# First layer-norm statistics split between VectorE and ScalarE; one-off PSUM evacuations moved to ScalarE; mask construction moved after the tridiagonalisation

A Trainium2 kernel in raw Bass, reviewed for correctness before it was run.

## The reference

~~~python
import numpy as np
import jax
import jax.numpy as jnp
def _softmax(x, axis=-1):
    return jax.nn.softmax(x, axis=axis)
def _gelu(x):
    return jax.nn.gelu(x, approximate=True)
def _silu(x):
    return jax.nn.silu(x)
def _sigmoid(x):
    return jax.nn.sigmoid(x)
def _layernorm(x, axis=-1, eps=1e-05):
    m = jnp.mean(x, axis=axis, keepdims=True)
    v = jnp.var(x, axis=axis, keepdims=True)
    return (x - m) / jnp.sqrt(v + eps)
def _scatter_add(tgt, idx, src, axis=0):
    return tgt.at[idx].add(src)
def _segment_sum(src, seg, n):
    return jax.ops.segment_sum(src, seg, n)
kernel_name = 'mk_adj_preln_d4_adj_r2_028454'
def setup_inputs(seed: int=0):
    np.random.seed(seed)
    _w = jnp.asarray
    def _rec_inputs():
        import jax
        import jax.numpy as jnp
        _gk = jax.random.key(seed)
        x = -0.000125 + 0.9999 * jax.random.normal(jax.random.fold_in(_gk, 1), (64, 128, 128), jnp.float32)
        _a = jax.random.bernoulli(jax.random.fold_in(_gk, 2), 0.03125, (128, 128))
        _a = jnp.logical_or(_a, jnp.swapaxes(_a, -1, -2))
        _a = jnp.logical_or(_a, jnp.eye(128, dtype=bool))
        _af = _a.astype(jnp.float32)
        _af = _af * jax.random.uniform(jax.random.fold_in(_gk, 3), (128, 128), jnp.float32, 0.05, 0.000488281)
        adj = _af
        return (x, adj)
    x, adj = _rec_inputs()
    def _L0_gnn_setup():
        import jax, jax.numpy as jnp
        import numpy as np
        B, T, D, H = (64, 1024, 128, 128)
        MAX_SKIP = 4
        def _lstm_last(Wih, Whh, bih, bhh, xs):
            N, _, Hd = xs.shape
            bias = bih + bhh
            def step(carry, x_t):
                h, c = carry
                g = x_t @ Wih.T + h @ Whh.T + bias
                i, f, gg, o = jnp.split(g, 4, axis=-1)
                c = jax.nn.sigmoid(f) * c + jax.nn.sigmoid(i) * jnp.tanh(gg)
                h = jax.nn.sigmoid(o) * jnp.tanh(c)
                return ((h, c), None)
            init = (jnp.zeros((N, Hd), xs.dtype), jnp.zeros((N, Hd), xs.dtype))
            (h_last, _), _ = jax.lax.scan(step, init, jnp.swapaxes(xs, 0, 1))
            return h_last
        key = jax.random.key(seed)
        ks = jax.random.split(key, 8)
        s = 0.05
        x = jax.random.normal(ks[0], (B, T, D), jnp.float32)
        adj = jax.random.uniform(ks[1], (T, T), jnp.float32) / T
        Wg0 = jax.random.normal(ks[2], (D, H), jnp.float32) * s
        bg0 = jnp.zeros((H,), jnp.float32)
        Wg1 = jax.random.normal(ks[3], (H, H), jnp.float32) * s
        bg1 = jnp.zeros((H,), jnp.float32)
        Wih = jax.random.normal(ks[4], (MAX_SKIP, 4 * H, H), jnp.float32) * s
        Whh = jax.random.normal(ks[5], (MAX_SKIP, 4 * H, H), jnp.float32) * s
        bih = jax.random.normal(ks[6], (MAX_SKIP, 4 * H), jnp.float32) * s
        bhh = jax.random.normal(ks[7], (MAX_SKIP, 4 * H), jnp.float32) * s
        return dict(x=x, adj=adj, Wg0=Wg0, bg0=bg0, Wg1=Wg1, bg1=bg1, Wih=Wih, Whh=Whh, bih=bih, bhh=bhh)
    _L0_gnn_all = _L0_gnn_setup()
    _L0_gnn_in = {k: v for k, v in _L0_gnn_all.items() if k in ('Wg0', 'bg0', 'Wg1', 'bg1', 'Wih', 'Whh', 'bih', 'bhh')}
    del _L0_gnn_all
    def _L1_gnn_setup():
        import jax, jax.numpy as jnp
        import numpy as np
        ALPHA = 0.2
        key = jax.random.key(seed)
        k1, k2, k3, k4 = jax.random.split(key, 4)
        B, N, Fin, Fout = (8, 1024, 128, 128)
        h = jax.random.normal(k1, (B, N, Fin), dtype=jnp.float32)
        adj = jax.random.randint(k2, (N, N), 0, 2).astype(jnp.float32)
        adj = jnp.maximum(adj, jnp.eye(N, dtype=jnp.float32))
        def xavier(k, shape, gain=1.414):
            fan_in, fan_out = (shape[0], shape[1])
            a = gain * np.sqrt(6.0 / (fan_in + fan_out))
            return jax.random.uniform(k, shape, dtype=jnp.float32, minval=-a, maxval=a)
        W = xavier(k3, (Fin, Fout))
        a = xavier(k4, (2 * Fout, 1))
        return {'h': h, 'adj_matrix': adj, 'W': W, 'a': a}
    _L1_gnn_all = _L1_gnn_setup()
    _L1_gnn_in = {k: v for k, v in _L1_gnn_all.items() if k in ('W', 'a')}
    del _L1_gnn_all
    def _L2_gnn_setup():
        import jax, jax.numpy as jnp
        import numpy as np
        NEG = -1e+30
        key = jax.random.key(seed)
        ks = jax.random.split(key, 4)
        B, T, C = (4, 2048, 128)
        x = jax.random.normal(ks[0], (B, T, C), dtype=jnp.float32)
        adj_mask = jax.random.normal(ks[1], (T, T), dtype=jnp.float32)
        Wqkv = jax.random.normal(ks[2], (C, 3 * C), dtype=jnp.float32) * (1.0 / np.sqrt(C))
        Wo = jax.random.normal(ks[3], (C, C), dtype=jnp.float32) * (1.0 / np.sqrt(C))
        return {'x': x, 'adj_mask': adj_mask, 'Wqkv': Wqkv, 'Wo': Wo}
    _L2_gnn_all = _L2_gnn_setup()
    _L2_gnn_in = {k: v for k, v in _L2_gnn_all.items() if k in ('Wqkv', 'Wo')}
    del _L2_gnn_all
    def _L3_gnn_setup():
        import jax, jax.numpy as jnp
        import numpy as np
        B, N, D_IN, HID, D_OUT = (64, 512, 128, 128, 128)
        key = jax.random.key(seed)
        kf, ka, kw1, kw2 = jax.random.split(key, 4)
        features = jax.random.normal(kf, (B, N, D_IN), dtype=jnp.float32)
        A = jax.random.uniform(ka, (N, N), dtype=jnp.float32)
        A = 0.5 * (A + A.T)
        lim1 = float(np.sqrt(6.0 / (D_IN + HID)))
        lim2 = float(np.sqrt(6.0 / (HID + D_OUT)))
        W1 = jax.random.uniform(kw1, (D_IN, HID), minval=-lim1, maxval=lim1, dtype=jnp.float32)
        b1 = jnp.zeros((HID,), jnp.float32)
        W2 = jax.random.uniform(kw2, (HID, D_OUT), minval=-lim2, maxval=lim2, dtype=jnp.float32)
        b2 = jnp.zeros((D_OUT,), jnp.float32)
        return {'features': features, 'A': A, 'W1': W1, 'b1': b1, 'W2': W2, 'b2': b2}
    _L3_gnn_all = _L3_gnn_setup()
    _L3_gnn_in = {k: v for k, v in _L3_gnn_all.items() if k in ('W1', 'b1', 'W2', 'b2')}
    del _L3_gnn_all
    return {'x': x, 'adj': adj, 'L0_gnn_Wg0': _L0_gnn_in['Wg0'], 'L0_gnn_bg0': _L0_gnn_in['bg0'], 'L0_gnn_Wg1': _L0_gnn_in['Wg1'], 'L0_gnn_bg1': _L0_gnn_in['bg1'], 'L0_gnn_Wih': _L0_gnn_in['Wih'], 'L0_gnn_Whh': _L0_gnn_in['Whh'], 'L0_gnn_bih': _L0_gnn_in['bih'], 'L0_gnn_bhh': _L0_gnn_in['bhh'], 'L1_gnn_W': _L1_gnn_in['W'], 'L1_gnn_a': _L1_gnn_in['a'], 'L2_gnn_Wqkv': _L2_gnn_in['Wqkv'], 'L2_gnn_Wo': _L2_gnn_in['Wo'], 'L3_gnn_W1': _L3_gnn_in['W1'], 'L3_gnn_b1': _L3_gnn_in['b1'], 'L3_gnn_W2': _L3_gnn_in['W2'], 'L3_gnn_b2': _L3_gnn_in['b2']}
def reference(x, adj, L0_gnn_Wg0, L0_gnn_bg0, L0_gnn_Wg1, L0_gnn_bg1, L0_gnn_Wih, L0_gnn_Whh, L0_gnn_bih, L0_gnn_bhh, L1_gnn_W, L1_gnn_a, L2_gnn_Wqkv, L2_gnn_Wo, L3_gnn_W1, L3_gnn_b1, L3_gnn_W2, L3_gnn_b2):
    import jax
    import jax.numpy as jnp
    def _L0_gnn_ref(x, adj, Wg0, bg0, Wg1, bg1, Wih, Whh, bih, bhh):
        import jax, jax.numpy as jnp
        import numpy as np
        B, T, D, H = (64, 1024, 128, 128)
        MAX_SKIP = 4
        def _lstm_last(Wih, Whh, bih, bhh, xs):
            N, _, Hd = xs.shape
            bias = bih + bhh
            def step(carry, x_t):
                h, c = carry
                g = x_t @ Wih.T + h @ Whh.T + bias
                i, f, gg, o = jnp.split(g, 4, axis=-1)
                c = jax.nn.sigmoid(f) * c + jax.nn.sigmoid(i) * jnp.tanh(gg)
                h = jax.nn.sigmoid(o) * jnp.tanh(c)
                return ((h, c), None)
            init = (jnp.zeros((N, Hd), xs.dtype), jnp.zeros((N, Hd), xs.dtype))
            (h_last, _), _ = jax.lax.scan(step, init, jnp.swapaxes(xs, 0, 1))
            return h_last
        h = jax.nn.relu(jnp.einsum('ts,bsh->bth', adj, x @ Wg0 + bg0))
        h = jax.nn.relu(jnp.einsum('ts,bsh->bth', adj, h @ Wg1 + bg1))
        Bv, Tv, Hd = h.shape
        for p in range(1, MAX_SKIP + 1):
            nw = Tv // p
            wins = h[:, :nw * p, :].reshape(Bv * nw, p, Hd)
            last = _lstm_last(Wih[p - 1], Whh[p - 1], bih[p - 1], bhh[p - 1], wins)
            idx = jnp.arange(nw) * p + (p - 1)
            h = h.at[:, idx, :].set(last.reshape(Bv, nw, Hd))
        return h
    def _L1_gnn_ref(h, adj_matrix, W, a):
        import jax, jax.numpy as jnp
        import numpy as np
        ALPHA = 0.2
        Fout = W.shape[1]
        Wh = jnp.einsum('bnf,fo->bno', h, W)
        a1, a2 = (a[:Fout, 0], a[Fout:, 0])
        s1 = Wh @ a1
        s2 = Wh @ a2
        e = s1[:, :, None] + s2[:, None, :]
        e = jnp.where(e >= 0, e, ALPHA * e)
        e = jnp.where(adj_matrix[None] == 0, -jnp.inf, e)
        attention = jax.nn.softmax(e, axis=-1)
        h_prime = jnp.einsum('bij,bjo->bio', attention, Wh)
        return h_prime
    def _L2_gnn_ref(x, adj_mask, Wqkv, Wo):
        import jax, jax.numpy as jnp
        import numpy as np
        NEG = -1e+30
        B, T, C = x.shape
        qkv = x @ Wqkv
        q, k, v = jnp.split(qkv, 3, axis=-1)
        scale = 1.0 / jnp.sqrt(jnp.asarray(C, dtype=x.dtype))
        scores = jnp.einsum('btd,bsd->bts', q, k) * scale + adj_mask
        causal = jnp.tril(jnp.ones((T, T), dtype=bool))
        scores = jnp.where(causal, scores, NEG)
        attn = jax.nn.softmax(scores, axis=-1)
        y = jnp.einsum('bts,bsd->btd', attn, v)
        return y @ Wo
    def _L3_gnn_ref(features, A, W1, b1, W2, b2):
        import jax, jax.numpy as jnp
        import numpy as np
        B, N, D_IN, HID, D_OUT = (64, 512, 128, 128, 128)
        deg = jnp.sum(A, axis=0) + jnp.sum(A, axis=1) - jnp.diagonal(A)
        d_inv_sqrt = jnp.where(deg > 0, jax.lax.rsqrt(deg), 0.0)
        L = jnp.diag(deg) - A
        L_norm = d_inv_sqrt[:, None] * L * d_inv_sqrt[None, :]
        _, U = jnp.linalg.eigh(L_norm)
        agg = jnp.einsum('mn,bnd->bmd', U.T, features)
        h = jax.nn.relu(agg @ W1 + b1)
        out = h @ W2 + b2
        return jnp.einsum('nm,bmd->bnd', U, out)
    h = jnp.maximum(_layernorm(x, axis=-1), 0.0)
    x = x + _L0_gnn_ref(h, adj, L0_gnn_Wg0, L0_gnn_bg0, L0_gnn_Wg1, L0_gnn_bg1, L0_gnn_Wih, L0_gnn_Whh, L0_gnn_bih, L0_gnn_bhh)
    h = jnp.maximum(_layernorm(x, axis=-1), 0.0)
    x = x + _L1_gnn_ref(h, adj, L1_gnn_W, L1_gnn_a)
    h = jnp.maximum(_layernorm(x, axis=-1), 0.0)
    x = x + _L2_gnn_ref(h, adj, L2_gnn_Wqkv, L2_gnn_Wo)
    h = jnp.maximum(_layernorm(x, axis=-1), 0.0)
    x = x + _L3_gnn_ref(h, adj, L3_gnn_W1, L3_gnn_b1, L3_gnn_W2, L3_gnn_b2)
    return x
_drawn_inputs = setup_inputs
def setup_inputs(seed=0):
    import zlib
    import numpy as np
    out = dict(_drawn_inputs(seed))
    spreads = {'L0_gnn_bg0': (0.0, 0.8),
     'L0_gnn_bg1': (0.0, 0.8),
     'L3_gnn_b1': (0.0, 0.1),
     'L3_gnn_b2': (0.0, 0.1)}
    factors = {'L0_gnn_Wg0': 8.0,
     'L0_gnn_Wg1': 8.0,
     'L0_gnn_Wih': 8.0,
     'L0_gnn_Whh': 8.0,
     'L0_gnn_bih': 2.958,
     'L0_gnn_bhh': 2.958}
    for name, (base, spread) in spreads.items():
        noise = np.random.default_rng([zlib.crc32(name.encode()), seed]).standard_normal(out[name].shape)
        drawn = base * np.exp(spread * noise) if base else spread * noise
        out[name] = jnp.asarray(drawn.astype(out[name].dtype))
    for name, factor in factors.items():
        out[name] = (out[name] * factor).astype(out[name].dtype)
    return out
~~~

## The kernel before

This version passed the check below.

Parts that the change does not touch are left out, as marked.

~~~python
from contextlib import ExitStack
import numpy as np
import concourse.bass as bass
from concourse import mybir
F32 = mybir.dt.float32
BF16 = mybir.dt.bfloat16
U32 = mybir.dt.uint32
ALU = mybir.AluOpType
ACT = mybir.ActivationFunctionType
AX = mybir.AxisListType
P = 128
B = 64
D = 128
GB = 4
NG = B // GB
W4 = GB * D
SKIPS = 4
ALPHA = 0.2
NEG = -1e30
EPS = 1e-5
BATCH = {1: 4, 2: 8, 3: 8, 4: 16}
STEPS = P - 2
POINTS = (32, 64)
KB = 16
NB = P // 2 // KB
PACE = (3, 3)
def ds(a, n):
    return slice(a, a + n)
def v4(t, s, f):
# ... lines 30 to 39 left out
STATS_AT = 0
PRE_AT = 6
FINISH_AT = 8
GRAPH_AT = 10
LSTM_AT = GRAPH_AT + NG + 2
# ... lines 45 to 90 left out
UNITS = timetable()
PIECES_AT, GATES_AT, PRODUCT_AT, FINISH_UNIT_AT = {}, {}, {}, {}
# ... lines 93 to 99 left out
FIRST_MIXER_STEPS = max(STEPS, UNITS[-1].finish_at + 1)
HALVES = 2 * (NG + 1)
GAT_H, ATT_H = 0, HALVES + 2
N_HALVES = ATT_H + HALVES + 1
SLOTS = [("gat", k) for k in range(-1, NG + 1)] + [("root", 3)] + [("att", k) for k in range(-1, NG + 1)] + [("root", 4)]
# ... lines 105 to 121 left out
HIST_AFTER = max(j for j in range(len(SLOTS)) if needs(SLOTS[j]) <= block_ends()[NB - 1] + 2)
BLOCKS_AFTER = {}
for _n in range(len(POINTS) * NB):
    BLOCKS_AFTER.setdefault(slot_of_block(_n), []).append(_n)
def build(nc, A_, out_d):
    with ExitStack() as ctx:
        sb = lambda n, s, d=F32: ctx.enter_context(nc.sbuf_tensor(n, s, d))
        sem = lambda n: ctx.enter_context(nc.semaphore(n))
        sems = lambda names: [sem(n) for n in names.split()]
        bank = [ctx.enter_context(nc.psum_tensor(f"bank{i}", [P, 512], F32)) for i in range(8)]
        ident, ident2, low, upper, sup, ones, iota_f, limit_row = [sb(n, [P, P]) for n in "ident ident2 low upper sup ones iota_f limit_row".split()]
# ... lines 133 to 136 left out
        XI = [sb(f"XI{i}", [P, 5]) for i in range(2)]
        ST, GAM = sb("ST", [P, P, 5]), sb("GAM", [P, P])
        V = ST[:, :, 2]
# ... lines 140 to 151 left out
        minus, tiny, sq4 = sb("minus", [P, 2]), sb("tiny", [P, 2]), sb("sq4", [P, 2, 2])
        gq, msk, oneh, aF, aB, zf, zb, Z, Zn, sq, Y, U, UT = [sb(n, [P, P]) for n in "gq msk oneh aF aB zf zb Z Zn sq Y U UT".split()]
        en8, pc, qc, esg = sb("en8", [P, 8]), sb("pc", [P, 7]), sb("qc", [P, 7]), sb("esg", [P, 7])
        X, HT = sb("X", [P, B, D]), sb("HT", [P, NG, P, GB])
        adjT, wg0, wg1, w1T, w1, wo, l3w1, l3w2 = [sb(n, [P, P]) for n in "adjT wg0 wg1 w1T w1 wo l3w1 l3w2".split()]
        brow, bias0, bias1 = sb("brow", [1, 3, P]), sb("bias0", [P, P]), sb("bias1", [P, P])
        wih, whh = sb("wih", [P, SKIPS, 4, P]), sb("whh", [P, SKIPS, 4, P])
        bl, bias = sb("bl", [P, 2, SKIPS * 4]), sb("bias", [P, SKIPS * 4])
        avec, wa = sb("avec", [P, 2]), sb("wa", [P, 2])
        qkvT, mqk, wvo = sb("qkvT", [P, 3, P]), sb("mqk", [P, P]), sb("wvo", [P, P])
        l3b1, b2r, b2rep = sb("l3b1", [P, 1]), sb("b2r", [1, P]), sb("b2rep", [P, P])
        gmask, cmask = sb("gmask", [P, P]), sb("cmask", [P, P])
        stat = sb("stat", [P, B, 6])
        mean, var, dm, rootv, rstd, nbias = [sb(n, [P, B]) for n in "mean var dm rootv rstd nbias".split()]
        T = [[sb(f"T{i}{k}", [P, W4]) for k in range(6)] for i in range(2)]
        sm = [sb(f"sm{i}", [P, 16]) for i in range(2)]
        G = [sb(f"G{i}", [P, 4, 512]) for i in range(2)]
        C = [sb(f"C{i}", [P, 512]) for i in range(2)]
        H = [sb(f"H{i}", [P, 512]) for i in range(2)]
        HTf = HT[:, :, :, :].rearrange("p g t b -> p (g t b)")
        DL = [g[:, :, :].rearrange("p a b -> p (a b)") for g in G]
        PB = [HTf[:, ds(2304 * i, 2304)] for i in range(2)]
        prod = HTf[:, ds(4608, 2048)]
        c_adj, w_in = sems("c_adj w_in")
        x_in = [sem(f"x_in{k}") for k in range(4)]
        out_done = [sem("out_done0"), sem("out_done1")]
        s_pool, s_const, identb_ready = sems("s_pool s_const identb_ready")
        deg_ps, dinv_in, dinv_rt, dinv_rep, ln_r, ln_t = sems("deg_ps dinv_in dinv_rt dinv_rep ln_r ln_t")
        x_ready, a_ready, oh_ready, s_ready, gx_ready, sa_ready, root_ready, p_ready, k_ready, v3_ready, vr_ready, q_ready, wr_ready = sems(
            "x_ready a_ready oh_ready s_ready gx_ready sa_ready root_ready p_ready k_ready v3_ready vr_ready q_ready wr_ready")
        td_in, td_rep, wy_ps, wy_sb, wy_v = sems("td_in td_rep wy_ps wy_sb wy_v")
        m_ready, dl_ready, p_done, pr_ready, sgn_ready, sum_ps, hist_in, hist_ps = sems(
            "m_ready dl_ready p_done pr_ready sgn_ready sum_ps hist_in hist_ps")
        lam_rdy, lam_ps, nrm_in, nrm_rt, z_rdy, z_ps, y_rdy, u_ps, u_sb = sems("lam_rdy lam_ps nrm_in nrm_rt z_rdy z_ps y_rdy u_ps u_sb")
        ch_e, ch_r, ch_n, ch_p, tw_in, tw_done = sems("ch_e ch_r ch_n ch_p tw_in tw_done")
        stats_in, rstd_rt, ln_rdy, pre_pe, pre_sb = sems("stats_in rstd_rt ln_rdy pre_pe pre_sb")
        a_h, a_s0, a_u1, a_s1, a_b0, a_h1, a_s2, a_u2, a_s3, a_b1, a_out = [sem("a_" + n) for n in "h s0 u1 s1 b0 h1 s2 u2 s3 b1 out".split()]
        l_pe, l_act, l_ig, l_fc, l_c, l_t, l_h = [sem("l_" + n) for n in "pe act ig fc c t h".split()]
        st_T, st_x = sem("st_T"), sem("st_x")
        g_h, g_T, g_hT, g_w, g_wh, g_m, g_e, g_PT, g_pT, g_o, g_x = [sem("g_" + n) for n in "h T hT w wh m e PT pT o x".split()]
        q_h, q_T, q_hT, q_g, q_gT, q_s, q_v, q_vs, q_m, q_e, q_PT, q_pT, q_o, q_x = [sem("q_" + n) for n in "h T hT g gT s v vs m e PT pT o x".split()]
        r_h, r_s0, r_a, r_s1, r_hid, r_s2, r_o2, r_s3, r_out = [sem("r_" + n) for n in "h s0 a s1 hid s2 o2 s3 out".split()]
        blk = ctx.enter_context(nc.Block())
        def half4(t):
            return t[:, :].rearrange("p (b d) -> p b d", b=GB)
        def by_window(a, x):
            return a.rearrange("p (g w b) -> p g w b", g=x.gb // GB, b=GB)
        def at_place(x, place):
            return HT[:, ds(x.b0 // GB, x.gb // GB), place:place + (x.nw - 1) * x.p + 1:x.p, :]
        def gate_bank(k):
            return bank[2 + k % 5]
        @blk.sync
        def _(e):
            e.dma_start(adj[:, :], A_["adj"]).then_inc(c_adj, 16)
            for k in range(4):
                e.dma_start(X[:, ds(16 * k, 16), :], A_["x"][ds(16 * k, 16)].rearrange("b t d -> t b d")).then_inc(x_in[k], 16)
            for g in range(NG):
                e.wait_ge(r_out, g + 1)
                e.dma_start(out_d[ds(g * GB, GB)].rearrange("b t d -> t b d"), half4(T[g % 2][5])).then_inc(out_done[g % 2], 16)
            for s in out_done:
                e.wait_ge(s, 16 * NG // 2)
        @blk.gpsimd
        def _(e):
            e.memset(ones[:, :], 1.0).then_inc(s_pool, 1)
            e.memset(half[:, :], 0.5).then_inc(s_pool, 1)
            e.memset(minus[:, :], -0.5).then_inc(s_pool, 1)
            e.memset(tiny[:, :], 1e-30).then_inc(s_pool, 1)
            e.memset(neg_half[:, :], -0.5).then_inc(s_pool, 1)
            e.memset(ST[:, STEPS:P, :], 0.0).then_inc(s_pool, 1)
            e.memset(GAM[:, STEPS:P], 0.0).then_inc(s_pool, 1)
            e.iota(iota_f[:, :], pattern=[[1, P]], base=0, channel_multiplier=0, allow_small_or_imprecise_dtypes=True).then_inc(s_pool, 1)
            e.iota(limit[:, :], pattern=[[0, 1]], base=-P, channel_multiplier=2, allow_small_or_imprecise_dtypes=True).then_inc(s_pool, 1)
            e.iota(limit_row[:, :], pattern=[[2, P]], base=-P, channel_multiplier=0, allow_small_or_imprecise_dtypes=True).then_inc(s_pool, 1)
            e.iota(grid[:, :], pattern=[[1, POINTS[0]]], base=0, channel_multiplier=POINTS[0], allow_small_or_imprecise_dtypes=True).then_inc(s_pool, 1)
            e.wait_ge(s_pool, 11)
            for t, op, base, cm, st in ((ident, ALU.is_equal, 0, 1, -1), (low, ALU.is_gt, 0, 1, -1), (upper, ALU.is_gt, 0, -1, 1), (sup, ALU.is_equal, -1, -1, 1)):
                e.affine_select(out=t[:, :], in_=ones[:, :], compare_op=op, fill=0.0, base=base, pattern=[[st, P]], channel_multiplier=cm).then_inc(s_const, 1)
            e.wait_ge(s_const, 4)
            e.tensor_copy(out=identb[:, :], in_=ident[:, :]).then_inc(identb_ready, 1)
            e.tensor_copy(out=XI[0][:, 2:3], in_=ident[:, 1:2]).then_inc(oh_ready, 1)
            e.tensor_tensor(out=ident2[:, :], in0=ident[:, :], in1=ident[:, :], op=ALU.add).then_inc(s_const, 1)
            e.tensor_copy(out=low12[:, :, 0], in_=low[:, :]).then_inc(s_const, 1)
            e.tensor_tensor(out=low12[:, :, 1], in0=low[:, :], in1=low[:, :], op=ALU.add).then_inc(s_const, 1)
            e.wait_ge(dinv_in, 1)
            e.tensor_tensor(out=col["root"][:, :], in0=col["inv"][:, :], in1=half[:, :], op=ALU.pow).then_inc(dinv_rt, 1)
            e.wait_ge(dinv_rep, 1)
            for i in range(STEPS):
                e.wait_ge(sa_ready, i + 1)
                e.tensor_tensor(out=col["root"][:, :], in0=sa[:, 0:1], in1=neg_half[:, :], op=ALU.pow).then_inc(root_ready, 1)
                if i < STEPS - 1:
                    e.wait_ge(gx_ready, i)
                    e.wait_ge(p_ready, i)
                    e.tensor_copy(out=XI[(i + 1) % 2][:, 2:3], in_=ident[:, ds(i + 2, 1)]).then_inc(oh_ready, 1)
            for ps, f in enumerate(POINTS):
                def table(b):
# ... lines 247 to 251 left out
                    e.tensor_tensor(out=v4(DL[n % 2], KB, f), in0=M[:, 0:f].unsqueeze(1).unsqueeze(1).to_broadcast([P, KB, 2, f]),
                                    in1=d2[:, ds(b * KB, KB), :].unsqueeze(3).to_broadcast([P, KB, 2, f]), op=ALU.subtract).then_inc(dl_ready, 1)
                table(0)
                for b in range(NB):
# ... lines 256 to 269 left out
            TP = lambda o, a, b, op: e.tensor_tensor(out=o, in0=a, in1=b, op=op)
# ... lines 271 to 294 left out
        def _(e):
            for t, src in ((adjT, "adjT"), (wg0, "Wg0"), (wg1, "Wg1"), (w1T, "W1T"), (w1, "W1"), (wo, "Wo"), (l3w1, "L3W1"), (l3w2, "L3W2")):
                e.dma_start(t[:, :], A_[src]).then_inc(w_in, 16)
            e.dma_start(qkvT[:, :, :], A_["WqkvT"].rearrange("(j k) c -> k j c", j=3)).then_inc(w_in, 16)
            e.dma_start(brow[0:1, 0, :], A_["bg0"].rearrange("(a n) -> a n", a=1)).then_inc(w_in, 16)
            e.dma_start(brow[0:1, 1, :], A_["bg1"].rearrange("(a n) -> a n", a=1)).then_inc(w_in, 16)
            e.dma_start(b2r[0:1, :], A_["b2"].rearrange("(a n) -> a n", a=1)).then_inc(w_in, 16)
            e.dma_start(l3b1[:, 0:1], A_["b1"].rearrange("(n a) -> n a", a=1)).then_inc(w_in, 16)
            e.dma_start(avec[:, :], A_["aT"]).then_inc(w_in, 16)
            e.dma_start(wih[:, :, :, :], A_["WihT"].rearrange("s h (g o) -> h s g o", g=4)).then_inc(w_in, 16)
            e.dma_start(whh[:, :, :, :], A_["WhhT"].rearrange("s h (g o) -> h s g o", g=4)).then_inc(w_in, 16)
            e.dma_start(bl[:, 0, :], A_["bihT"]).then_inc(w_in, 16)
            e.dma_start(bl[:, 1, :], A_["bhhT"]).then_inc(w_in, 16)
            def ln(g, done):
                for b in range(g * GB, (g + 1) * GB):
                    i = e.activation(T[g % 2][0][:, ds(b % GB * D, D)], X[:, b, :], ACT.Relu, bias=nbias[:, b:b + 1], scale=rstd[:, b:b + 1])
                i.then_inc(done, 1)
            def copy(dst, src, done):
                e.copy(out=dst[:, :], in_=src[:, :]).then_inc(done, 1)
            def root(n):
                e.wait_ge(stats_in, n)
                e.activation(rootv[:, :], var[:, :], ACT.Sqrt).then_inc(rstd_rt, 1)
            for i in range(FIRST_MIXER_STEPS):
                if i == FINISH_AT:
                    root(1)
                    e.wait_ge(ln_rdy, 1)
                    ln(0, a_h)
                g = i - GRAPH_AT
                if 0 <= g - 1 < NG:
                    e.wait_ge(a_b0, g)
                    e.activation(T[(g - 1) % 2][2][:, :], T[(g - 1) % 2][5][:, :], ACT.Relu).then_inc(a_h1, 1)
                if 0 <= g < NG:
                    e.wait_ge(a_s0, g + 1)
                    copy(T[g % 2][1], bank[2], a_u1)
                if 0 <= g < NG - 1:
                    ln(g + 1, a_h)
                if 0 <= g - 1 < NG:
                    e.wait_ge(a_s2, g)
                    copy(T[(g - 1) % 2][3], bank[4], a_u2)
                if 0 <= g - 2 < NG:
                    e.wait_ge(a_b1, g - 1)
# ... lines 336 to 343 left out
                for w in range(3 * i, 3 * i + 3):
                    for x, q in GATES_AT.get(w, []):
                        gate, k, n = gates(x.s)[q], x.k0 + q, x.n
                        if x.index >= 2 and q == 0:
                            e.wait_ge(l_h, x.index - 1)
                        e.wait_ge(l_pe, k + 1)
                        e.activation(G[x.h][:, gate, 0:n], gate_bank(k)[:, 0:n], ACT.Tanh if gate == 2 else ACT.Sigmoid,
                                     bias=bias[:, 4 * (x.p - 1) + gate:4 * (x.p - 1) + gate + 1]).then_inc(l_act, 1)
            root(2)
            e.wait_ge(ln_rdy, 2)
            for j, (kind, k) in enumerate(SLOTS):
# ... lines 355 to 357 left out
                else:
# ... lines 359 to 361 left out
                    if 0 <= g < NG:
                        e.wait_ge(ms, g + 1)
                        for b in range(GB):
                            i = e.activation(T[g % 2][4][:, ds(b * P, P)], T[g % 2][3][:, ds(b * P, P)], ACT.Exp,
                                             bias=sm[g % 2][:, 4 + b:5 + b], accum_out=sm[g % 2][:, 8 + b:9 + b])
                        i.then_inc(es, 1)
                    if nx < NG:
                        ln(nx, hs)
                    if 0 <= g < NG:
                        e.wait_ge(PTs, g + 1)
                        copy(T[g % 2][5], bank[3 * (g % 2) + 2], pTs)
                    if nx < NG:
                        e.wait_ge(Ts, nx + 1)
                        copy(T[nx % 2][1], bank[3 * (nx % 2)], hTs)
                        e.wait_ge(ws, nx + 1)
                        copy(T[nx % 2][2], bank[3 * (nx % 2) + 1], whs)
                for n in BLOCKS_AFTER.get(j, []):
                    ps, b = divmod(n, NB)
# ... lines 380 to 384 left out
            for it in range(NG // 2):
# ... lines 386 to 388 left out
                for g in pair:
                    e.wait_ge(r_s0, g + 1)
                    copy(T[g % 2][1], bank[4 * (g % 2)], r_a)
                for g in pair:
                    e.wait_ge(r_s1, g + 1)
                    e.activation(T[g % 2][2][:, :], bank[4 * (g % 2) + 1][:, :], ACT.Relu, bias=l3b1[:, 0:1]).then_inc(r_hid, 1)
        @blk.tensor
        def _(e):
            bc = lambda v: v.to_broadcast([P, P])
            mm = lambda out, l, r, start=True, stop=True: e.matmul(out, l, r, start=start, stop=stop)
            def each(dst, lhs, rhs):
                for b in range(GB):
                    i = mm(dst[:, ds(b * P, P)], lhs(b), rhs(b))
                return i
            def turn(dst, src):
# ... lines 404 to 414 left out
            e.transpose(bank[0][:, 0:P], Ln[:, :], ident[:, :]).then_inc(ln_t, 1)
            def one_off():
                e.wait_ge(w_in, 16 * 18)
                mm(bank[2][0:1, 0:P], ones[:, 0:1], adjT[:, :]).then_inc(pre_pe, 1)
                mm(bank[3][:, 0:2], w1T[:, :], avec[:, :]).then_inc(pre_pe, 1)
                mm(bank[4][:, 0:P], qkvT[:, 0, :], qkvT[:, 1, :]).then_inc(pre_pe, 1)
                mm(bank[5][:, 0:P], qkvT[:, 2, :], wo[:, :]).then_inc(pre_pe, 1)
                mm(bank[6][:, 0:P], ones[0:1, :], b2r[0:1, :]).then_inc(pre_pe, 1)
            def one_off_biases():
                e.wait_ge(pre_sb, 5)
                mm(bank[3][:, ds(P, P)], brow[0:1, 2, :], brow[0:1, 0, :]).then_inc(pre_pe, 1)
                mm(bank[4][:, ds(P, P)], brow[0:1, 1, :], brow[0:1, 2, :]).then_inc(pre_pe, 1)
            def window(w):
                i, place = divmod(w, 3)
# ... lines 429 to 431 left out
                if i == PRE_AT + 2 and place == 0:
                    one_off_biases()
                if place == 0 and 0 <= g < NG:
                    if g == 0:
                        e.wait_ge(pre_sb, 7)
                    e.wait_ge(a_h, g + 1)
                    each(bank[2], part(T[g % 2][0]), whole(adjT)).then_inc(a_s0, 1)
                if place == 0 and 0 <= g - 2 < NG:
                    e.wait_ge(a_u2, g - 1)
                    if g > 2:
                        e.wait_ge(a_b1, g - 2)
                    mm(bank[5][:, :], wg1[:, :], T[g % 2][3][:, :]).then_inc(a_s3, 1)
                if place == 1 and 0 <= g < NG:
                    e.wait_ge(a_u1, g + 1)
                    if g:
                        e.wait_ge(a_b0, g)
                    each(bank[3], part(T[g % 2][1]), whole(wg0)).then_inc(a_s1, 1)
                if place == 2 and 0 <= g - 1 < NG:
                    e.wait_ge(a_h1, g)
                    each(bank[4], part(T[(g - 1) % 2][2]), whole(adjT)).then_inc(a_s2, 1)
                for x, q, state in PIECES_AT.get(w, []):
                    gate, k, n, h = gates(x.s)[q], x.k0 + q, x.n, x.h
                    o = gate_bank(k)[:, 0:n]
                    if not state:
                        if k == 0:
                            e.wait_ge(a_out, NG)
                        if q == 0 and x.needs is not None:
                            e.wait_ge(l_h, x.needs + 1)
                        if k >= 5:
# ... lines 461 to 495 left out
            def residual_turns(k):
                for g in range(3 * k, min(3 * k + 3, NG)):
                    if g >= 4:
                        e.wait_ge(st_x, g - 3)
                    for b in range(GB):
                        t = e.transpose(bank[4 + g % 4][:, ds(b * P, P)], HT[:, g, :, b], ident[:, :])
                    t.then_inc(st_T, 1)
            residual_turns(0)
            e.wait_ge(wy_sb, 4)
            e.transpose(bank[2][:, 0:P], Nm[:, :], ident[:, :]).then_inc(wy_ps, 1)
            for k in range(6):
                e.wait_ge(wy_sb, 6 + 3 * k)
                mm(bank[0][:, 0:P], NT[:, :], Nm[:, :]).then_inc(wy_ps, 1)
                mm(bank[1][:, 0:P], Nm[:, :], NT[:, :]).then_inc(wy_ps, 1)
                if k < 5:
                    residual_turns(k + 1)
                e.wait_ge(wy_sb, 8 + 3 * k)
                mm(bank[2][:, 0:P], Nm[:, :], XT[:, :]).then_inc(wy_ps, 1)
            e.wait_ge(wy_sb, 25)
            mm(bank[0][:, 0:P], TT_[:, :], VT[:, :]).then_inc(wy_ps, 1)
            e.wait_ge(wy_sb, 26)
            mm(bank[1][:, 0:P], D_[:, :], VT[:, :]).then_inc(wy_ps, 1)
            e.wait_ge(wy_sb, 27)
            e.wait_ge(identb_ready, 1)
            for j, (kind, k) in enumerate(SLOTS):
                if kind != "root":
                    es, PTs, hs, Ts, pTs, whs, os_ = ((g_e, g_PT, g_h, g_T, g_pT, g_wh, g_o) if kind == "gat" else
                                                      (q_e, q_PT, q_h, q_T, q_pT, q_vs, q_o))
                    g, nx = k - 1, k + 1
                    t, bk = T[g % 2], bank[3 * (g % 2):]
                    if 0 <= g < NG:
                        e.wait_ge(es, g + 1)
                        turn(bk[2], t[4]).then_inc(PTs, 1)
                    if nx < NG:
                        e.wait_ge(hs, nx + 1)
                        turn(bk[0], t[0]).then_inc(Ts, 1)
                    if 0 <= g < NG:
                        e.wait_ge(pTs, g + 1)
                        e.wait_ge(whs, g + 1)
                        each(bk[1], part(t[5]), part(t[2] if kind == "gat" else H[g % 2])).then_inc(os_, 1)
                    if nx < NG and kind == "gat":
                        e.wait_ge(g_hT, nx + 1)
                        if nx >= 2:
                            e.wait_ge(g_x, nx - 1)
                        each(bk[1], part(t[1]), whole(w1))
                        for b in range(GB):
                            mm(bk[0][:, b:b + 1], t[1][:, ds(b * P, P)], wa[:, 0:1])
                        mm(bk[2][:, :], bc(wa[:, 1:2]), t[1][:, :]).then_inc(g_w, 1)
                    elif nx < NG:
                        e.wait_ge(q_hT, nx + 1)
                        if nx >= 2:
                            e.wait_ge(q_x, nx - 1)
                        mm(bk[1][:, :], mqk[:, :], t[1][:, :]).then_inc(q_g, 1)
                        each(bk[0], part(t[1]), whole(wvo)).then_inc(q_v, 1)
                        e.wait_ge(q_gT, nx + 1)
                        each(bk[2], part(t[2]), part(t[1])).then_inc(q_s, 1)
                for n in BLOCKS_AFTER.get(j, []):
# ... lines 553 to 555 left out
                    for q in range(chunks):
                        i = mm(bank[7][:, :], identb[:, :], sg[n % 2][:, ds(512 * q, 512)], start=(b == 0 and q == 0), stop=(b == NB - 1 and q == chunks - 1))
                    i.then_inc(sum_ps, 1)
                if j == HIST_AFTER:
# ... lines 560 to 586 left out
        def _(e):
            c = lambda n: col[n][:, :]
            TT = lambda o, a, b, op: e.tensor_tensor(out=o, in0=a, in1=b, op=op)
            STT = lambda o, a, s, b, o0, o1: e.scalar_tensor_tensor(out=o, in0=a, scalar=s, in1=b, op0=o0, op1=o1)
            TS = lambda o, a, s1, s2, o0, o1=None: e.tensor_scalar(o, a, s1, s2, o0, *([o1] if o1 else []))
            link = Chain(e, ch_e)
            net = Chain(e, ch_n)
            def rows(b):
                return e.bn_stats(out=stat[:, b, :], in_=X[:, b, :])
            def stats_1():
                net(TT(mean[:, :], stat[:, :, 1], stat[:, :, 4], ALU.add))
                net(TT(dm[:, :], stat[:, :, 1], stat[:, :, 4], ALU.subtract))
                net(TT(var[:, :], stat[:, :, 2], stat[:, :, 5], ALU.add))
                net(TS(var[:, :], var[:, :], 1.0 / D, EPS, ALU.mult, ALU.add))
                net(TT(dm[:, :], dm[:, :], dm[:, :], ALU.mult))
                net(STT(var[:, :], dm[:, :], 0.25, var[:, :], ALU.mult, ALU.add))
                e.reciprocal(out=var[:, :], in_=var[:, :]).then_inc(stats_in, 1)
            def stats_2(n):
                e.wait_ge(rstd_rt, n)
                net(e.reciprocal(out=dm[:, :], in_=rootv[:, :]))
                net(TT(dm[:, :], dm[:, :], var[:, :], ALU.mult))
                net(TT(dm[:, :], dm[:, :], rootv[:, :], ALU.add))
                net(TS(rstd[:, :], dm[:, :], 0.5, None, ALU.mult))
                STT(nbias[:, :], mean[:, :], -0.5, rstd[:, :], ALU.mult, ALU.mult).then_inc(ln_rdy, 1)
            def one_off():
                net(TS(gmask[:, :], adj[:, :], 0.0, NEG, ALU.is_equal, ALU.mult))
                net(TS(cmask[:, :], upper[:, :], NEG, None, ALU.mult))
                net(TT(sq[:, :], ones[:, :], upper[:, :], ALU.subtract))
                net(TT(sq[:, :], sq[:, :], adj[:, :], ALU.mult))
                net(TT(cmask[:, :], cmask[:, :], sq[:, :], ALU.add))
                e.wait_ge(w_in, 16 * 18)
                net(TT(bias[:, :], bl[:, 0, :], bl[:, 1, :], ALU.add))
                e.wait_ge(pre_pe, 5)
                e.tensor_copy(out=brow[0:1, 2, :], in_=bank[2][0:1, 0:P]).then_inc(pre_sb, 1)
                e.tensor_copy(out=wa[:, :], in_=bank[3][:, 0:2]).then_inc(pre_sb, 1)
                e.tensor_copy(out=mqk[:, :], in_=bank[4][:, 0:P]).then_inc(pre_sb, 1)
                e.tensor_copy(out=wvo[:, :], in_=bank[5][:, 0:P]).then_inc(pre_sb, 1)
                e.tensor_copy(out=b2rep[:, :], in_=bank[6][:, 0:P]).then_inc(pre_sb, 1)
            def one_off_biases():
                e.wait_ge(pre_pe, 7)
                e.tensor_copy(out=bias0[:, :], in_=bank[3][:, ds(P, P)]).then_inc(pre_sb, 1)
                e.tensor_copy(out=bias1[:, :], in_=bank[4][:, ds(P, P)]).then_inc(pre_sb, 1)
            def first_mixer(i, place):
                g = i - GRAPH_AT
                j = i - STATS_AT
                if 0 <= j < 8:
                    e.wait_ge(x_in[j // 2], 16)
                    for b in range(8 * j + (0, 4, 6)[place], 8 * j + (4, 6, 8)[place]):
                        r = rows(b)
                    net(r)
                if place == 0 and i == PRE_AT + 1:
                    one_off()
                if place == 0 and i == PRE_AT + 3:
                    one_off_biases()
                if place == 0 and i == FINISH_AT:
                    stats_1()
                if place == 2 and i == FINISH_AT:
                    stats_2(1)
                if place == 0 and 0 <= g - 1 < NG:
                    e.wait_ge(a_s1, g)
                    TT(half4(T[(g - 1) % 2][5]), half4(bank[3]), bias0[:, :].unsqueeze(1).to_broadcast([P, GB, P]), ALU.add).then_inc(a_b0, 1)
                if place == 2 and 0 <= g - 2 < NG:
                    e.wait_ge(a_s3, g - 1)
                    TT(half4(T[g % 2][4]), half4(bank[5]), bias1[:, :].unsqueeze(1).to_broadcast([P, GB, P]), ALU.add).then_inc(a_b1, 1)
                if place == 2:
                    for x in PRODUCT_AT.get(i, []):
                        u, h, n = x.index, x.h, x.n
                        e.wait_ge(l_act, x.k0 + 2)
                        if u >= 2:
                            e.wait_ge(l_h, u - 1)
                        TT((T[h][2] if x.s else C[h])[:, 0:n], G[h][:, 0, 0:n], G[h][:, 2, 0:n], ALU.mult).then_inc(l_ig, 1)
# ... lines 658 to 660 left out
                if i in FINISH_UNIT_AT:
                    x = FINISH_UNIT_AT[i]
                    u, h, n = x.index, x.h, x.n
                    if place == 0 and x.s:
                        e.wait_ge(l_fc, x.c)
                        e.wait_ge(l_ig, u + 1)
                        TT(C[h][:, 0:n], T[h][4][:, 0:n], T[h][2][:, 0:n], ALU.add).then_inc(l_c, 1)
                    if place == 1:
                        e.wait_ge(l_t, u + 1)
                        o = by_window(H[h][:, 0:n], x) if x.s < x.p - 1 else at_place(x, x.p - 1)
                        TT(o, by_window(G[h][:, 3, 0:n], x), by_window(T[h][3][:, 0:n], x), ALU.mult).then_inc(l_h, 1)
            def residual(g):
                e.wait_ge(st_T, g + 1)
                xg = X[:, ds(g * GB, GB), :]
                TT(xg, half4(bank[4 + g % 4]), xg, ALU.add).then_inc(st_x, 1)
                e.wait_ge(st_x, g + 1)
                for b in range(g * GB, (g + 1) * GB):
                    r = rows(b)
                net(r)
            def add_output(g, es, os_, xs):
                m, bk = sm[g % 2], bank[3 * (g % 2):]
                e.wait_ge(es, g + 1)
                net(e.reciprocal(out=m[:, 12:16], in_=m[:, 8:12]))
                e.wait_ge(os_, g + 1)
                for b in range(GB):
                    xb = X[:, g * GB + b, :]
                    i = STT(xb, bk[1][:, ds(b * P, P)], m[:, 12 + b:13 + b], xb, ALU.mult, ALU.add)
                i.then_inc(xs, 1)
                e.wait_ge(xs, g + 1)
                for b in range(g * GB, (g + 1) * GB):
                    r = rows(b)
                net(r)
            def gat_scores(g):
                t, bk, m = T[g % 2], bank[3 * (g % 2):], sm[g % 2]
                e.wait_ge(g_w, g + 1)
                net(e.tensor_copy(out=m[:, 0:GB], in_=bk[0][:, 0:GB]))
                for b in range(GB):
                    i = STT(t[3][:, ds(b * P, P)], bk[2][:, ds(b * P, P)], m[:, b:b + 1], gmask[:, :], ALU.add, ALU.add)
                net(i)
                net(STT(t[3][:, :], t[3][:, :], ALPHA, t[3][:, :], ALU.mult, ALU.max))
                e.tensor_reduce(out=m[:, 4:8], in_=half4(t[3]), axis=AX.X, op=ALU.max, negate=True).then_inc(g_m, 1)
            def att_scores(g):
# ... lines 703 to 705 left out
                e.wait_ge(q_s, g + 1)
                net(STT(half4(t[3]), half4(bk[2]), float(D) ** -0.5, cmask[:, :].unsqueeze(1).to_broadcast([P, GB, P]), ALU.mult, ALU.add))
                e.tensor_reduce(out=m[:, 4:8], in_=half4(t[3]), axis=AX.X, op=ALU.max, negate=True).then_inc(q_m, 1)
            def attentions(h):
                if h >= N_HALVES:
                    return
                if h < GAT_H + HALVES:
                    k, second = divmod(h - GAT_H, 2)
                    if not second and k < NG:
                        gat_scores(k)
                    if second and k >= 1:
                        add_output(k - 1, g_e, g_o, g_x)
                elif h == ATT_H - 2:
# ... lines 719 to 721 left out
                elif h < ATT_H + HALVES:
                    k, second = divmod(h - ATT_H, 2)
                    if not second and k < NG:
                        att_scores(k)
                    if second and k >= 1:
                        add_output(k - 1, q_e, q_o, q_x)
                else:
# ... lines 729 to 731 left out
            link(e.reduce_sum(out=c("rowsum"), in_=adj[:, :], axis=AX.X))
            link(e.tensor_tensor_reduce(out=A1[:, :], in0=adj[:, :], in1=ident[:, :], scale=1.0, scalar=0.0, op0=ALU.mult, op1=ALU.add, accum_out=c("diag")))
            link(TT(c("deg"), c("rowsum"), c("diag"), ALU.subtract))
            e.wait_ge(deg_ps, 1)
# ... lines 736 to 788 left out
                    e.wait_ge(wr_ready, i + 1)
                    STT(A[:, rest], bank[7][:, rest], v3, A1[:, rest], ALU.mult, ALU.add).then_inc(a_ready, 1)
                    e.wait_ge(a_ready, i + 2)
            TT(W01[:, 0:P], A[:, :], ident[:, :], ALU.mult).then_inc(td_in, 1)
            TT(W01[:, P:2 * P], A[:, :], sup[:, :], ALU.mult).then_inc(td_in, 1)
            e.wait_ge(td_rep, 1)
            link.note(e.memset(de[:, 2 * P:2 * P + 1], 0.0))
            link(e.tensor_copy(out=de[:, 0:2 * P], in_=bank[3][:, 0:2 * P]))
            d, ee = de[:, 0:P], de[:, P + 1:2 * P + 1]
            w = Chain(e, wy_sb)
            w(TT(A1[:, :], GAM[:, :], ident[:, :], ALU.mult))
            w(e.reduce_sum(out=c("gcol"), in_=A1[:, :], axis=AX.X))
            e.wait_ge(wy_ps, 2)
            w(e.tensor_copy(out=VT[:, :], in_=bank[1][:, 0:P]))
            w(STT(Nm[:, :], bank[0][:, 0:P], c("gcol"), upper[:, :], ALU.mult, ALU.mult))
            residual(0)
            e.wait_ge(wy_ps, 3)
            w(e.tensor_copy(out=NT[:, :], in_=bank[2][:, 0:P]))
            w(TT(XT[:, :], ident[:, :], NT[:, :], ALU.subtract))
            for k in range(6):
                g = 3 * k + 1
                if g < NG:
                    residual(g)
                e.wait_ge(wy_ps, 3 + 3 * k + 2)
                w(e.tensor_copy(out=Nm[:, :], in_=bank[0][:, 0:P]))
                w(e.tensor_copy(out=NT[:, :], in_=bank[1][:, 0:P]))
                for g in (3 * k + 2, 3 * k + 3):
                    if g < NG:
                        residual(g)
                e.wait_ge(wy_ps, 3 + 3 * k + 3)
                w(TT(XT[:, :], bank[2][:, 0:P], XT[:, :], ALU.add))
# ... lines 820 to 1000 left out
            for it in range(NG // 2):
                pair = (2 * it, 2 * it + 1)
                for g in pair:
                    e.wait_ge(r_s2, g + 1)
                    TT(half4(T[g % 2][3]), half4(bank[4 * (g % 2) + 2]), b2rep[:, :].unsqueeze(1).to_broadcast([P, GB, P]), ALU.add).then_inc(r_o2, 1)
                for g in pair:
                    e.wait_ge(r_s3, g + 1)
                    if g >= 2:
                        e.wait_ge(out_done[g % 2], 16 * (g // 2))
                    TT(half4(T[g % 2][5]), half4(bank[4 * (g % 2) + 3]), X[:, ds(g * GB, GB), :], ALU.add).then_inc(r_out, 1)
def kernel(x, adj, L0_gnn_Wg0, L0_gnn_bg0, L0_gnn_Wg1, L0_gnn_bg1, L0_gnn_Wih, L0_gnn_Whh, L0_gnn_bih, L0_gnn_bhh,
           L1_gnn_W, L1_gnn_a, L2_gnn_Wqkv, L2_gnn_Wo, L3_gnn_W1, L3_gnn_b1, L3_gnn_W2, L3_gnn_b2):
# ... lines 1013 to 1026 left out
    A_ = {n: nc.dram_tensor(f"in_{n}", a.shape, F32, kind="ExternalInput").ap() for n, a in arrays.items()}
    out_d = nc.dram_tensor("out_x", (B, P, D), F32, kind="ExternalOutput").ap()
# ... lines 1029 to 1032 left out
~~~

## The change

The change takes work off VectorE during the early tridiagonalisation steps. Half of the first layer norm's row statistics are computed on ScalarE as a mean pass and a squared-deviation pass, stored in the same six-field layout that `bn_stats` produces. ScalarE also copies the one-off weight products and bias rows out of PSUM. The two attention masks are built later, in the WY phase, where VectorE has slack before the second mixer needs them.

~~~diff
--- before.py
+++ after.py
@@ -184,8 +184,9 @@
             "m_ready dl_ready p_done pr_ready sgn_ready sum_ps hist_in hist_ps")
         lam_rdy, lam_ps, nrm_in, nrm_rt, z_rdy, z_ps, y_rdy, u_ps, u_sb = sems("lam_rdy lam_ps nrm_in nrm_rt z_rdy z_ps y_rdy u_ps u_sb")
         ch_e, ch_r, ch_n, ch_p, tw_in, tw_done = sems("ch_e ch_r ch_n ch_p tw_in tw_done")
         stats_in, rstd_rt, ln_rdy, pre_pe, pre_sb = sems("stats_in rstd_rt ln_rdy pre_pe pre_sb")
+        st_zero, st_mean, st_copy, st_act, mask_rdy = sems("st_zero st_mean st_copy st_act mask_rdy")
         a_h, a_s0, a_u1, a_s1, a_b0, a_h1, a_s2, a_u2, a_s3, a_b1, a_out = [sem("a_" + n) for n in "h s0 u1 s1 b0 h1 s2 u2 s3 b1 out".split()]
         l_pe, l_act, l_ig, l_fc, l_c, l_t, l_h = [sem("l_" + n) for n in "pe act ig fc c t h".split()]
         st_T, st_x = sem("st_T"), sem("st_x")
         g_h, g_T, g_hT, g_w, g_wh, g_m, g_e, g_PT, g_pT, g_o, g_x = [sem("g_" + n) for n in "h T hT w wh m e PT pT o x".split()]
@@ -216,8 +217,9 @@
             e.memset(half[:, :], 0.5).then_inc(s_pool, 1)
             e.memset(minus[:, :], -0.5).then_inc(s_pool, 1)
             e.memset(tiny[:, :], 1e-30).then_inc(s_pool, 1)
             e.memset(neg_half[:, :], -0.5).then_inc(s_pool, 1)
+            e.memset(stat[:, :, :], 0.0).then_inc(st_zero, 1)
             e.memset(ST[:, STEPS:P, :], 0.0).then_inc(s_pool, 1)
             e.memset(GAM[:, STEPS:P], 0.0).then_inc(s_pool, 1)
             e.iota(iota_f[:, :], pattern=[[1, P]], base=0, channel_multiplier=0, allow_small_or_imprecise_dtypes=True).then_inc(s_pool, 1)
             e.iota(limit[:, :], pattern=[[0, 1]], base=-P, channel_multiplier=2, allow_small_or_imprecise_dtypes=True).then_inc(s_pool, 1)
@@ -313,8 +315,31 @@
                 e.copy(out=dst[:, :], in_=src[:, :]).then_inc(done, 1)
             def root(n):
                 e.wait_ge(stats_in, n)
                 e.activation(rootv[:, :], var[:, :], ACT.Sqrt).then_inc(rstd_rt, 1)
+            e.wait_ge(st_zero, 1)
+            for k in range(4):
+                e.wait_ge(x_in[k], 16)
+                if k >= 2:
+                    e.wait_ge(st_act, k - 1)
+                mine = [b for b in range(16 * k, 16 * k + 16) if b % 8 >= 4]
+                for b in mine:
+                    e.activation(T[k % 2][b % 16 // 8][:, ds(b % GB * D, D)], X[:, b, :], ACT.Copy, scale=1.0 / D, accum_out=stat[:, b, 1:2]).then_inc(st_mean, 1)
+                e.wait_ge(st_mean, 8 * (k + 1))
+                pairs = stat[:, ds(16 * k, 16), :].rearrange("p (c h) f -> p c h f", h=8)[:, :, 4:8, :]
+                e.copy(out=pairs[:, :, :, 4], in_=pairs[:, :, :, 1]).then_inc(st_copy, 1)
+                for b in mine:
+                    i = e.activation(T[k % 2][2 + b % 16 // 8][:, ds(b % GB * D, D)], X[:, b, :], ACT.Square, bias=stat[:, b, 1:2], scale=-1.0, accum_out=stat[:, b, 2:3])
+                i.then_inc(st_act, 1)
+            e.wait_ge(pre_pe, 5)
+            e.copy(out=brow[0:1, 2, :], in_=bank[2][0:1, 0:P]).then_inc(pre_sb, 1)
+            e.copy(out=wa[:, :], in_=bank[3][:, 0:2]).then_inc(pre_sb, 1)
+            e.copy(out=mqk[:, :], in_=bank[4][:, 0:P]).then_inc(pre_sb, 1)
+            e.copy(out=wvo[:, :], in_=bank[5][:, 0:P]).then_inc(pre_sb, 1)
+            e.copy(out=b2rep[:, :], in_=bank[6][:, 0:P]).then_inc(pre_sb, 1)
+            e.wait_ge(pre_pe, 7)
+            e.copy(out=bias0[:, :], in_=bank[3][:, ds(P, P)]).then_inc(pre_sb, 1)
+            e.copy(out=bias1[:, :], in_=bank[4][:, ds(P, P)]).then_inc(pre_sb, 1)
             for i in range(FIRST_MIXER_STEPS):
                 if i == FINISH_AT:
                     root(1)
                     e.wait_ge(ln_rdy, 1)
@@ -516,8 +541,9 @@
             e.wait_ge(wy_sb, 26)
             mm(bank[1][:, 0:P], D_[:, :], VT[:, :]).then_inc(wy_ps, 1)
             e.wait_ge(wy_sb, 27)
             e.wait_ge(identb_ready, 1)
+            e.wait_ge(mask_rdy, 1)
             for j, (kind, k) in enumerate(SLOTS):
                 if kind != "root":
                     es, PTs, hs, Ts, pTs, whs, os_ = ((g_e, g_PT, g_h, g_T, g_pT, g_wh, g_o) if kind == "gat" else
                                                       (q_e, q_PT, q_h, q_T, q_pT, q_vs, q_o))
@@ -607,39 +633,30 @@
                 net(TT(dm[:, :], dm[:, :], var[:, :], ALU.mult))
                 net(TT(dm[:, :], dm[:, :], rootv[:, :], ALU.add))
                 net(TS(rstd[:, :], dm[:, :], 0.5, None, ALU.mult))
                 STT(nbias[:, :], mean[:, :], -0.5, rstd[:, :], ALU.mult, ALU.mult).then_inc(ln_rdy, 1)
-            def one_off():
+            def masks():
                 net(TS(gmask[:, :], adj[:, :], 0.0, NEG, ALU.is_equal, ALU.mult))
                 net(TS(cmask[:, :], upper[:, :], NEG, None, ALU.mult))
                 net(TT(sq[:, :], ones[:, :], upper[:, :], ALU.subtract))
                 net(TT(sq[:, :], sq[:, :], adj[:, :], ALU.mult))
-                net(TT(cmask[:, :], cmask[:, :], sq[:, :], ALU.add))
-                e.wait_ge(w_in, 16 * 18)
-                net(TT(bias[:, :], bl[:, 0, :], bl[:, 1, :], ALU.add))
-                e.wait_ge(pre_pe, 5)
-                e.tensor_copy(out=brow[0:1, 2, :], in_=bank[2][0:1, 0:P]).then_inc(pre_sb, 1)
-                e.tensor_copy(out=wa[:, :], in_=bank[3][:, 0:2]).then_inc(pre_sb, 1)
-                e.tensor_copy(out=mqk[:, :], in_=bank[4][:, 0:P]).then_inc(pre_sb, 1)
-                e.tensor_copy(out=wvo[:, :], in_=bank[5][:, 0:P]).then_inc(pre_sb, 1)
-                e.tensor_copy(out=b2rep[:, :], in_=bank[6][:, 0:P]).then_inc(pre_sb, 1)
-            def one_off_biases():
-                e.wait_ge(pre_pe, 7)
-                e.tensor_copy(out=bias0[:, :], in_=bank[3][:, ds(P, P)]).then_inc(pre_sb, 1)
-                e.tensor_copy(out=bias1[:, :], in_=bank[4][:, ds(P, P)]).then_inc(pre_sb, 1)
+                TT(cmask[:, :], cmask[:, :], sq[:, :], ALU.add).then_inc(mask_rdy, 1)
             def first_mixer(i, place):
                 g = i - GRAPH_AT
                 j = i - STATS_AT
                 if 0 <= j < 8:
                     e.wait_ge(x_in[j // 2], 16)
-                    for b in range(8 * j + (0, 4, 6)[place], 8 * j + (4, 6, 8)[place]):
+                    if j == 0 and place == 0:
+                        e.wait_ge(st_zero, 1)
+                    for b in range(8 * j + (0, 2, 3)[place], 8 * j + (2, 3, 4)[place]):
                         r = rows(b)
                     net(r)
                 if place == 0 and i == PRE_AT + 1:
-                    one_off()
-                if place == 0 and i == PRE_AT + 3:
-                    one_off_biases()
+                    e.wait_ge(w_in, 16 * 18)
+                    net(TT(bias[:, :], bl[:, 0, :], bl[:, 1, :], ALU.add))
                 if place == 0 and i == FINISH_AT:
+                    e.wait_ge(st_copy, 4)
+                    e.wait_ge(st_act, 4)
                     stats_1()
                 if place == 2 and i == FINISH_AT:
                     stats_2(1)
                 if place == 0 and 0 <= g - 1 < NG:
@@ -800,8 +817,9 @@
             w(e.reduce_sum(out=c("gcol"), in_=A1[:, :], axis=AX.X))
             e.wait_ge(wy_ps, 2)
             w(e.tensor_copy(out=VT[:, :], in_=bank[1][:, 0:P]))
             w(STT(Nm[:, :], bank[0][:, 0:P], c("gcol"), upper[:, :], ALU.mult, ALU.mult))
+            masks()
             residual(0)
             e.wait_ge(wy_ps, 3)
             w(e.tensor_copy(out=NT[:, :], in_=bank[2][:, 0:P]))
             w(TT(XT[:, :], ident[:, :], NT[:, :], ALU.subtract))
~~~

## The check

The check is the build for the chip, then a run in the instruction-level simulator with its race detector on. The run must end, and the outputs must be finite and agree with the reference within bounds. The ways it can end:

A. it passes
B. a data race: two accesses to the same memory (SBUF, PSUM or DRAM) that nothing orders, a PSUM bank conflict among them
C. a semaphore race: a wait that different increments can meet, or an increment or clear that is not ordered with a wait and can change what the wait sees
D. deadlock or hang: instructions wait on each other for ever, whether the build finds the cycle, the simulator stops, or the run times out
E. NaN or inf turns up in an output or on the way
F. wrong values: finite, but they differ from the reference by more than the check allows
G. a read of memory that was never written or still holds another tile's data, or an access out of bounds
H. the build refuses the kernel: no space, an operand or instruction that the hardware rules do not allow, or a check of the builder such as low-precision accumulation
I. the chip stops the program with an error

## The review, before the run

**Statistics layout.** `stats_1` forms `mean` as field 1 plus field 4, `dm` as field 1 minus field 4, and `var` as field 2 plus field 5.
- For ScalarE rows, field 1 is sum(x/128), field 4 is a copy of it, field 2 is sum((mean-x)^2) and field 5 is the zero from `e.memset(stat[:, :, :], 0.0)`.
- So `mean` is twice the mean, `dm` is 0, and `var` is sum/128 + EPS. This agrees with the `bn_stats` form.
- VectorE takes offsets 0–1, 2 and 3 of each eight over the three places. ScalarE takes `b % 8 >= 4`. All 64 rows are covered once.

**Order on `stat`.**
- The memset signals `st_zero`. ScalarE waits on it before its loop, and VectorE waits on it at `j == 0 and place == 0`, before its first row.
- `st_mean` rises 8 per trip, and `wait_ge(st_mean, 8 * (k + 1))` stands before both the field-4 copy and the Square that reads the mean as bias.
- VectorE waits `st_copy` 4 and `st_act` 4 before `stats_1`. `st_act` sits on the last Square of each trip, the same in-order pattern as the existing Exp with `accum_out`.
- The strided field-4 copy has step 48 and step 6. It passes over rows 16k+8 to 16k+11, which VectorE may be writing, but shares no byte with them. Only a detector that used bounding ranges would object.
- Later `rows` calls in `residual` come after `st_act` 4, so ScalarE's reads are finished.

**Scratch `T`.** For each k, Copy writes `T[k%2][0..1]` and Square writes `T[k%2][2..3]`, in eight distinct 128-column slots each. Reuse at k=2 and k=3 waits `st_act` 1 and 2. The mixer's later writes are ordered by `st_act` 4, then `stats_in`, then `root(1)`.

**Possible cycle.** ScalarE now waits `pre_pe` 5 and 7 before `root(1)`.
- `pre_pe` 7 comes from TensorE at step 8, place 0, which needs `pre_sb` 5 from ScalarE. That in turn needs `pre_pe` 5 from TensorE's earlier `one_off`.
- VectorE blocks at step 8, place 0 on `st_act`, which ScalarE signals before either `pre_pe` wait.
- VectorE then blocks at step 8, place 2 on `rstd_rt`, which now depends on TensorE's step 8, place 0. The kernel already has this shape: place 2 waits `a_s3`, which TensorE issues at place 0 of the same step. TensorE therefore reaches place 0 without VectorE's place 2. No cycle.

**PSUM banks 2–6.**
- ScalarE reads after `pre_pe` 5.
- TensorE rewrites banks 3 and 4 only after `pre_sb` 5, and bank 2 only after `pre_sb` 7.
- ScalarE reads the bias halves after `pre_pe` 7.
- `pre_sb` still receives exactly seven increments, now all from ScalarE.
- VectorE's reads of `bias0` and `bias1` follow `a_s1` and `a_s3`, which TensorE issues after its `pre_sb` 7 wait.
- `wa`, `mqk` and `wvo` are covered by the same wait, and `b2rep` is read much later.

**Masks.**
- `gmask`, `cmask` and `sq` are computed in order through `net`. The last write signals `mask_rdy`.
- TensorE waits `mask_rdy` before SLOTS, so VectorE's reads after `g_w` or `q_s` are ordered.
- `mask_rdy` is signalled before `wy_sb` 5, and TensorE waits it after `wy_sb` 27, so nothing hangs.
- `upper` is used on the line just above. `adj` was still read at step 7 of a uniform loop, and the visible code after the loop does not write it. `sq` is its own tensor.

**Other points checked.**
- `s_pool` still counts 11.
- `bias` is finished at step 7, before `ln_rdy`, which ScalarE waits on.
- By the named list, semaphores total about 122, under 256.
- The Copy scale is an immediate. The Square bias is a [P,1] operand, like the existing Relu. Everything is fp32.
- `accum_out` overwrites, as the existing reuse of `sm` without zeroing shows.

The place that deserves the least trust is the interleaved ownership of `stat`, together with the longer ScalarE preamble ahead of `root(1)`.

A 88%, B 4%, C 1%, D 2%, E 1%, F 2%, G 1%, H 1%, I 0%.

Forecast: A

## The result

The version passed the check. It also gave the right result on a Trainium2 chip.

## An earlier try

An earlier version of this change gave wrong values:

~~~text
output 0 (64, 128, 128): relative error 2.878e-02 (under 2e-2 is asked for); farthest at (60, 1, 18): 1.3122426271438599 for 0.556423544883728
~~~

From that version to this one:

~~~diff
--- before.py
+++ after.py
@@ -327,19 +327,19 @@
                 e.wait_ge(st_mean, 8 * (k + 1))
                 pairs = stat[:, ds(16 * k, 16), :].rearrange("p (c h) f -> p c h f", h=8)[:, :, 4:8, :]
                 e.copy(out=pairs[:, :, :, 4], in_=pairs[:, :, :, 1]).then_inc(st_copy, 1)
                 for b in mine:
                     i = e.activation(T[k % 2][2 + b % 16 // 8][:, ds(b % GB * D, D)], X[:, b, :], ACT.Square, bias=stat[:, b, 1:2], scale=-1.0, accum_out=stat[:, b, 2:3])
                 i.then_inc(st_act, 1)
             e.wait_ge(pre_pe, 5)
             e.copy(out=brow[0:1, 2, :], in_=bank[2][0:1, 0:P]).then_inc(pre_sb, 1)
             e.copy(out=wa[:, :], in_=bank[3][:, 0:2]).then_inc(pre_sb, 1)
-            e.activation(mqk[:, :], bank[4][:, 0:P], ACT.Copy, scale=float(D) ** -0.5).then_inc(pre_sb, 1)
+            e.copy(out=mqk[:, :], in_=bank[4][:, 0:P]).then_inc(pre_sb, 1)
             e.copy(out=wvo[:, :], in_=bank[5][:, 0:P]).then_inc(pre_sb, 1)
             e.copy(out=b2rep[:, :], in_=bank[6][:, 0:P]).then_inc(pre_sb, 1)
             e.wait_ge(pre_pe, 7)
             e.copy(out=bias0[:, :], in_=bank[3][:, ds(P, P)]).then_inc(pre_sb, 1)
             e.copy(out=bias1[:, :], in_=bank[4][:, ds(P, P)]).then_inc(pre_sb, 1)
             for i in range(FIRST_MIXER_STEPS):
                 if i == FINISH_AT:
                     root(1)
                     e.wait_ge(ln_rdy, 1)
~~~

## Which parts matter

Each of these was run through the same check:

- the change without its part at lines 220 to 317 (from `e.memset(ST[:, STEPS:P, :], 0.0).then_inc(s_pool, 1)`) of the kernel before: deadlocked ("DeadlockException: Deadlock detected! / simulate(): machine quiescent with 32 timeline(s) still parked — deadlock: /   core 0 I-124: parked on SemWait { wait: SyncWait { sync_type: semaphore, id: 122, ant_name: Some("sa_ready"), wait_mode: sem_ge_imm, wait_value: Some(2), wait_reg: None }, receive_overhead_ns: 35 }")

## Why

The change rests on four things: the layout of `stat`, waits on ScalarE's own accumulator outputs, an unchanged `pre_sb` protocol, and plain copies out of PSUM.

**Layout.** `stats_1` adds fields 1 and 4 for `mean`, subtracts them for `dm`, and adds fields 2 and 5 for `var`. For ScalarE's rows, field 1 is the full mean and field 4 is a copy of it. Field 2 is the sum of (mean − x)², and field 5 is the zero from `e.memset(stat[:, :, :], 0.0).then_inc(st_zero, 1)`. `mean` is then twice the mean, which `STT(nbias[:, :], mean[:, :], -0.5, ...)` halves, and `dm` is 0. If field 4 of ScalarE's rows kept its zero, with `st_copy` still raised, `mean` would be half its proper size and `dm` nonzero, giving finite but wrong values (not run).

**Zeroing before use.** ScalarE waits on `st_zero` before its loop, and VectorE waits on it before its first `rows` call. The run without the part at lines 220 to 317 bears on this. That part holds the memset and ScalarE's new block, so nothing raises `st_zero`.
- In code order, GpSimd's preamble comes first and no longer signals `st_zero`.
- VectorE's `e.wait_ge(st_zero, 1)` stands in `first_mixer` at `j == 0 and place == 0`, which is step 0.
- GpSimd's `e.wait_ge(sa_ready, i + 1)` asks for 2 at i = 1, the value in the message.

GpSimd would therefore wait for VectorE, and VectorE for an increment that no longer exists. The lines that raise `sa_ready` are left out, so this reading fits the message but is not proved by it. The run shows that the waits depend on the part. It says nothing about the arithmetic.

**Accumulator reads.** The Square takes `bias=stat[:, b, 1:2]`, which the Copy pass on the same engine has just written. Eight Copies per trip raise `st_mean`, and `e.wait_ge(st_mean, 8 * (k + 1))` asks for 8, 16, 24 and 32. The Trainium skill's page "VectorE: DVE Perf Modes" reports that a ScalarE accumulator output used unguarded as the next op's `scale` is read stale on trn2. Here the field-4 copy is the next op after the last Copy, while eight instructions stand between each row's Copy and its Square, so without this wait the field-4 copy would be nearest to that case (not run).

**Reuse of T.** Trips 0 and 2 share `T[0]`, and trips 1 and 3 share `T[1]`. The wait `e.wait_ge(st_act, k - 1)` asks for 1 at k = 2 and 2 at k = 3, so each earlier trip has finished.

**PSUM hand-over.** ScalarE copies after `pre_pe` reaches 5 and 7. TensorE writes the biases after `pre_sb` 5 and starts the mixer after `pre_sb` 7. The count is still seven, now all from ScalarE. At step 8, before `stats_1`, VectorE newly waits on `st_copy` and `st_act`, and ScalarE raises both before it waits on `pre_pe`. VectorE's `rstd_rt` wait in `stats_2(1)` now does depend on `pre_pe` 7, which TensorE raises at step 8, place 0; the run ended, so no cycle formed there.

**Plain copies.** The earlier try decides this point. It wrote `mqk` with `ACT.Copy, scale=float(D) ** -0.5`, while `att_scores` still applied `float(D) ** -0.5`. The scores were then scaled by 1/128 instead of about 0.088, which tends to flatten the softmax. That version failed at relative error 2.878e-02. The only difference from it to this one is `e.copy(out=mqk[:, :], in_=bank[4][:, 0:P])`, which restores a single scale.

**Masks.** `mask_rdy` rises on the last mask write, and TensorE waits on it before SLOTS. VectorE's mask reads follow `g_w` or `q_s`, which TensorE raises later. The masks are both written and read on VectorE. The write of `gmask` goes through `net`, but the last write of `cmask` signals `mask_rdy` instead. No run drops `mask_rdy`.

**Not settled.** No run tests single waits. Nothing shown measures whether the change is faster.

## On a chip

The result states that this version also gave the right result on a Trainium2 chip. The check's race detector already counts a PSUM bank conflict among its races. The Trainium skill's page "PSUM — Partial Sum Buffer" says that on silicon two engines meeting in one bank and quadrant raise an error and can give wrong data, and the right result is consistent with none having met. How many chip runs or inputs were tried is not shown.

## The review in hindsight

The forecast was right. The deciding steps were the field-by-field match of ScalarE's rows to `stats_1`, and the argument on "Possible cycle". That argument placed `st_act` before both `pre_pe` waits and showed that TensorE reaches step 8, place 0 without VectorE's place 2.

One real gap is the value carried by the moved copies. The review says "`wa`, `mqk` and `wvo` are covered by the same wait", which settles their order only. The earlier try failed on exactly the `mqk` copy, through a second factor of `float(D) ** -0.5`. Comparing the removed `tensor_copy` with the new `e.copy`, and following `mqk` to the scale in `att_scores`, would have closed that point explicitly.

A small one is "semaphores total about 122, under 256". The count agrees with the named lists, but the deadlock message gives `sa_ready` id 122, and it is the 23rd semaphore made. If ids are consecutive, they start at 100 and end at 221, and if no lower id is free the margin is thinner than the sentence suggests.

## What to carry to other kernels

When an evacuation moves to another engine, check that its value stays the same as well as its order: a scale folded into the copy must be removed where it was applied before. When a second producer fills part of a statistics buffer, map each field through the consumer's formula, including fields that must be zero or duplicated. When a new wait is added, find its increment in the code, because the run without that part deadlocked. An accumulator output read by the next instruction on the same engine needs a completion wait or an explicit drain.
